# A change to a kernel

A Trainium2 kernel in Tile for eight cores. Each change is traced through the code before it is run; then its result is given, and at the end why.

## The inputs

From the reference program:

~~~python
kernel_name = 'mk_audio_tower_d1_tok_aud1d512_c5a754'
~~~

The reference program's inputs, by name, type and shape, before any split over the cores:

~~~text
x: bfloat16 [64, 80000]
L0_attn_Wk: bfloat16 [512, 32]
L0_attn_bk: bfloat16 [32]
L0_attn_Wq: bfloat16 [512, 32]
L0_attn_bq: bfloat16 [32]
L0_attn_Wv: bfloat16 [512, 512]
L0_attn_bv: bfloat16 [512]
L0_attn_set_weights: bfloat16 [4]
L0_attn_pos_freqs: bfloat16 [8]
L0_attn_Wg: bfloat16 [512, 512]
L0_attn_bg: bfloat16 [512]
L0_attn_pos_weight: bfloat16 [1]
L0_attn_Wo: bfloat16 [512, 512]
L0_attn_bo: bfloat16 [512]
L0_ffn_Wg: bfloat16 [512, 16]
L0_ffn_bg: bfloat16 [16]
L0_ffn_We: bfloat16 [16, 512, 512]
L0_ffn_be: bfloat16 [16, 512]
~~~

## The kernel

This version passes the check below. Lines that stand in the diff are not repeated here, as marked.

~~~python
import numpy as np
import ml_dtypes
import concourse.bass as bass
from concourse import mybir
from concourse.libnrt import PhysicalAddress, logical_to_physical_core_id, get_dma_mask_from_physical
BF = mybir.dt.bfloat16
F32 = mybir.dt.float32
U32 = mybir.dt.uint32
ACT = mybir.ActivationFunctionType
ALU = mybir.AluOpType
ENG = mybir.EngineType
PI = 3.1415925
NTOK = 157
PADT = 160
EPS = 1e-5
def input_shard_spec():
    return {"x": (("core_a", "core_b", "hbm"), None)}
def _consts():
    n = 512
    k = np.arange(n)[:, None].astype(np.float64)
    t = np.arange(n)[None, :].astype(np.float64)
    D = np.cos(np.pi * (2.0 * t + 1.0) * k / (2.0 * n))
    s = np.full((n, 1), np.sqrt(2.0 / n))
    s[0, 0] = np.sqrt(1.0 / n)
    D = (s * D).astype(np.float32).astype(np.float64)
    dbar = D.mean(0)
    Dc = D - dbar[None, :]
    bf = ml_dtypes.bfloat16
    c = {}
    c["dt"] = np.stack([D[0::2, :256].T, D[1::2, :256].T]).astype(np.float32).astype(bf)
    M = np.concatenate([0.5 * (Dc[:, :256] + Dc[:, 511:255:-1]), 0.5 * (Dc[:, :256] - Dc[:, 511:255:-1])], 1)
    c["dc"] = np.ascontiguousarray(M.reshape(4, 128, 4, 8, 16).transpose(3, 1, 0, 2, 4).reshape(8, 128, 256)).astype(np.float32).astype(bf)
    tp = np.arange(128)[:, None]
    tt = np.arange(PADT)[None, :]
    main = (tp <= tt).astype(np.float32)
    p = np.arange(128)
    bd = np.zeros((128, 4, 32), np.float32)
    for q in range(128):
        bd[q, q // 32, q % 32:] = 1.0
    valid = np.zeros((128, 4), np.float32)
    for q in range(128):
        if q % 32 < NTOK - 128:
            valid[q, q // 32] = 1.0
    c["cb"] = np.concatenate([np.eye(128), main, bd.reshape(128, 128), valid, np.ones((128, 1)), np.zeros((128, 3))], 1).astype(np.float32).astype(bf)
    f = np.zeros((128, 16 + 320 + 16), np.float32)
    cosrow = (p % 64) < 32
    f[:, 0] = np.where(cosrow, -1.0, 1.0)
    f[:, 1] = np.where(cosrow, -PI / 2, 0.0)
    f[:, 2] = np.where((p % 16) < 8, 0.25, 0.0)
    sidx = (p % 32) // 8
    for q in range(128):
        f[q, 3 + sidx[q]] = 1.0
        f[q, 7 + q // 32] = 1.0
    f[:, 11] = -0.5
    f[:, 12] = 0.5
    f[:, 16:176] = np.arange(PADT)[None, :]
    f[:, 176:336] = 1.0 / np.sqrt((np.arange(PADT)[None, :] + 1.0) * 8.0)
    f[:, 336:352] = np.arange(16)[None, :]
    c["cf"] = f
    c["dbar"] = dbar.astype(np.float32)[None, :].astype(bf)
    return c
def kernel(tc, ins, outs):
    nc = tc.nc
    out = outs[0]
    x = ins["x"]
    P = {k[3:]: v for k, v in ins.items() if k.startswith("L0_")}
    C = {k: nc.inline_tensor(v, name="c_" + k) for k, v in _consts().items()}
    V, S, G, T = nc.vector, nc.scalar, nc.gpsimd, nc.tensor
    We = P["ffn_We"]
# ... lines 70 to 76 stand in the diff
            return psp.tile([128, 512], F32, name=name, tag="P", bufs=5)
        def pst():
# ... lines 79 to 85 stand in the diff
            e.dma_start(out=xg[g][:, 0:4, :], in_=x[4 * g:4 * g + 4, 0:65536].rearrange("b (p f) -> p b f", f=512))
            for j in range(4):
                e2.dma_start(out=xg[g][32 * j:32 * j + 28, 4, :],
                             in_=x[4 * g + j, 65536:156 * 512].rearrange("(p f) -> p f", f=512))
            e2.dma_start(out=xg[g][28:128:32, 4, 0:128], in_=x[4 * g:4 * g + 4, 156 * 512:80000])
        cb = cst.tile([128, 424], BF, name="cb")
        cf = cst.tile([128, 352], F32, name="cf")
# ... lines 93 to 111 stand in the diff
        nc.sync.dma_start(out=dt[:], in_=C["dt"].rearrange("e (c p) k -> p (e c) k", p=128))
        def bcast(name, vec, n):
            t = cst.tile([128, n], BF, name=name)
            G.dma_start(out=t[:], in_=vec[None, :].to_broadcast([128, n]))
            return t
        bcol = cst.tile([128, 4], BF, name="bcol")
        for i, b in enumerate(("bk", "bk", "bq", "bq")):
            G.dma_start(out=bcol[32 * i:32 * i + 32, 0:1], in_=P["attn_" + b][:, None])
        bgc = cst.tile([128, 4], BF, name="bgc")
        with nc.allow_non_contiguous_dma(reason="small bias"):
            G.dma_start(out=bgc[:], in_=P["attn_bg"].rearrange("(c p) -> p c", p=128))
        fr = cst.tile([128, 1], BF, name="fr")
        for o in (64, 72):
            G.dma_start(out=fr[o:o + 8, :], in_=P["attn_pos_freqs"][:, None])
        bv = bcast("bv", P["attn_bv"], 512)
        bo = bcast("bo", P["attn_bo"], 512)
        sw = bcast("sw", P["attn_set_weights"], 4)
        pw = bcast("pw", P["attn_pos_weight"], 1)
# ... lines 130 to 146 stand in the diff
            dn = wrk.tile(shape, F32, name=nm + "dn")
# ... lines 148 to 175 stand in the diff
        fkq = fkv[:, :, 0:128]
        fv = fkv[:, :, 128:640]
        fg = fgt[:, :, :]
        def fw():
            pk_ = ps("pfk")
            for k in range(4):
                T.matmul(pk_[0:64, 0:64], lhsT=dc[:, k, :], rhs=wkq[:, k, :], start=(k == 0), stop=(k == 3))
            V.tensor_copy(fsl[:, 0:128].rearrange("p (a b n) -> p a b n", a=2, b=2),
                          pk_[0:64, 0:64].rearrange("p (a n) -> p a n", a=2)[:, :, None, :].to_broadcast([64, 2, 2, 32]))
            for n, w in ((128, wv), (640, wg)):
                pp = ps("pf")
# ... lines 187 to 192 stand in the diff
                    cc.remote_dma_broadcast_einops(dst[:], src, remote_sem=cc.sems[n], repeat="R (c p) f -> S (R p) c f", sizes={"c": 4})
                for n, (dst, src) in enumerate(parts):
                    cc.wait_inc(cc.sems[n], 16, acquire=[dst[:]])
        def late_loads():
            V.tensor_copy(wo[0:1, 0, 0:1], fkv[0:1, 0, 0:1])
            nc.sync.dma_start(out=wo[:], in_=wr(P["attn_Wo"]))
        kT = [cst.tile([128, 4, 160], BF, name=f"kT{g}") for g in range(2)]
        qT = [cst.tile([128, 4, 160], BF, name=f"qT{g}") for g in range(2)]
        amat = [cst.tile([128, 5, 160], BF, name=f"amat{g}") for g in range(2)]
        atl = [cst.tile([128, 2, 4, 32], BF, name=f"atl{g}") for g in range(2)]
        def prep():
            frf = cst.tile([128, 1], F32, name="frf")
            V.tensor_copy(frf[64:80, :], fr[64:80, :])
            pf = cst.tile([128, 160], F32, name="pf")
            pr = cst.tile([128, 160], F32, name="pr")
            h = slice(64, 80)
            V.tensor_scalar(pf[h, :], cf[h, 16:176], frf[h, :], cf[h, 2:3], ALU.mult, ALU.add)
            V.tensor_scalar(pr[h, :], pf[h, :], 12582912.0, None, ALU.add)
            V.tensor_scalar(pr[h, :], pr[h, :], 12582912.0, None, ALU.subtract)
            V.tensor_tensor(pf[h, :], pf[h, :], pr[h, :], ALU.subtract)
            pk = cst.tile([128, 160], BF, name="pk")
            S.activation(pk[h, :], pf[h, :], ACT.Sin, scale=2 * PI)
            pq = cst.tile([128, 160], BF, name="pq")
            V.scalar_tensor_tensor(pq[h, :], pk[h, :], cs[h, :], cf[h, 176:336], ALU.mult, ALU.mult)
            pqn = cst.tile([128, 160], BF, name="pqn")
            V.scalar_tensor_tensor(pqn[h, :], pk[h, :], csh[h, :], cf[h, 176:336], ALU.mult, ALU.mult)
            for g in range(2):
                V.tensor_copy(kT[g][h, :, :], pk[h, None, :].to_broadcast([16, 4, 160]))
                V.tensor_copy(qT[g][h, :, :], pqn[h, None, :].to_broadcast([16, 4, 160]))
            pa = ps("pa")
            T.matmul(pa[:, 0:160], lhsT=pk[h, 0:128], rhs=pq[h, :], start=True, stop=True)
            pb = ps("pb")
            pkt = cst.tile([128, 4, 32], BF, name="pkt")
            V.tensor_copy(pkt[h, :, :], pk[h, None, 128:160].to_broadcast([16, 4, 32]))
            T.matmul(pb[:, 0:128], lhsT=pkt[h, :, :].rearrange("p a b -> p (a b)"),
                     rhs=pq[h, None, 128:160].to_broadcast([16, 4, 32]), start=True, stop=True)
            for g in range(2):
                G.tensor_copy(amat[1][:, 4, :], amat[0][:, 4, :]) if g else V.tensor_tensor(amat[g][:, 4, :], pa[:, 0:160], maskm, ALU.mult)
                G.tensor_copy(atl[1][:, 1, :, :], atl[0][:, 1, :, :]) if g else V.tensor_tensor(atl[g][:, 1, :, :].rearrange("p a b -> p (a b)"), pb[:, 0:128], maskbd, ALU.mult)
# ... lines 232 to 238 stand in the diff
        kTt = two([128, 4, 32], "kTt")
        idx = two([128, 4, 8], "idx", U32)
        gate = two([128, 4], "gate", F32)
        gatet = two([128, 2], "gatet", F32)
        r1, s1, nm1, ssq1, mu1 = (two([128, 5], n, F32) for n in ("r1", "s1", "nm1", "ssq1", "mu1"))
        r2, ssq2, sm2, mu2 = (two([128, 6], n, F32) for n in ("r2", "ssq2", "sm2", "mu2"))
# ... lines 245 to 257 stand in the diff
            V.tensor_tensor(var, mu, mu, ALU.mult)
            V.scalar_tensor_tensor(var, ssq, 1.0 / 512, var, ALU.mult, ALU.subtract)
            V.tensor_scalar(var, var, EPS, None, ALU.add)
# ... lines 261 to 293 stand in the diff
            for c in range(4):
                T.matmul(o, lhsT=fkq[:, c, :], rhs=xT[g][:, c, 2 * u:2 * u + 2, :], start=(c == 0), stop=(c == 3))
            t = wrk.tile([128, 320], F32, name="tkq")
            S.activation(t[:], o, ACT.Tanh, bias=bkq[:])
            V.scalar_tensor_tensor(t[:], t[:], cf[:, 0:1], t[:], ALU.mult, ALU.max)
            S.activation(kT[g][0:64, 2 * u:2 * u + 2, :], t[0:64, :].rearrange("p (b t) -> p b t", b=2), ACT.Sin,
                         scale=PI, bias=cf[0:64, 1:2])
            q = wrk.tile([128, 2, 160], BF, name="qraw")
            S.activation(q[64:128, :, :], t[64:128, :].rearrange("p (b t) -> p b t", b=2), ACT.Sin,
                         scale=PI, bias=cf[64:128, 1:2])
            V.tensor_tensor(qT[g][0:64, 2 * u:2 * u + 2, :], q[64:128, :, :],
                            wn[64:128, None, :].to_broadcast([64, 2, 160]), ALU.mult)
        def vval(g, i):
            if vv[g] is None:
                alloc(vv, g, "vv")
            pp = ps("pv")
            for c in range(4):
                T.matmul(pp[:], lhsT=tok(xT[g], xTt[g], c, i), rhs=fv[:, c, :], start=(c == 0), stop=(c == 3))
            V.tensor_tensor(vv[g][:, i, :], pp[:], bv[:], ALU.add)
        def gt(g, u, d):
            if th[g] is None:
                alloc(th, g, "th", (128, 4, 4, 160))
            pp = ps("pg")
            for c in range(4):
                T.matmul(pp[:, 0:320], lhsT=fg[:, c, 128 * d:128 * d + 128], rhs=xT[g][:, c, 2 * u:2 * u + 2, :],
                         start=(c == 0), stop=(c == 3))
            S.activation(th[g][:, d, 2 * u:2 * u + 2, :], pp[:, 0:320].rearrange("p (b t) -> p b t", b=2), ACT.Tanh,
                         scale=0.5, bias=bg2[:, d:d + 1])
        def am(g, u):
            pp = ps("pA")
            for b in range(2):
                T.matmul(pp[:, 160 * b:160 * b + 160], lhsT=kT[g][0:80, 2 * u + b, 0:128], rhs=qT[g][0:80, 2 * u + b, :],
                         start=(b == 0), stop=(b == 1), skip_group_check=True)
            V.tensor_tensor(amat[g][:, 2 * u:2 * u + 2, :], pp[:, 0:320].rearrange("p (b t) -> p b t", b=2),
                            maskm[:, None, :].to_broadcast([128, 2, 160]), ALU.mult)
        def amt(g):
            pp = ps("pAt")
            G.tensor_copy(kTt[g][0:80, :, :], kT[g][0:80, :, 128:160])
            T.matmul(pp[:, 0:128], lhsT=kTt[g][0:80, :, :].rearrange("p a b -> p (a b)"), rhs=qT[g][0:80, :, 128:160], start=True, stop=True)
            V.tensor_tensor(atl[g][:, 0, :, :].rearrange("p a b -> p (a b)"), pp[:, 0:128], maskbd, ALU.mult)
        def hs(g, i):
            if base[g] is None:
                alloc(base, g, "base")
            pp = ps("ph")
            for e in range(2):
# ... lines 339 to 348 stand in the diff
            pp = pst2()
            dsl = slice(128 * d, 128 * d + 128)
            for b in range(2):
                j = 2 * u + b
                T.matmul(pp[:, b, 0:320], lhsT=vv[g][:, j, dsl], rhs=amat[g][:, j:5:4 - j, :], start=True, stop=False,
                         skip_group_check=True)
                T.matmul(pp[:, b, 0:320].rearrange("p (s t) -> p s t", s=2)[:, :, 128:160],
                         lhsT=vv[g][:, 4, dsl], rhs=atl[g][:, :, j, :], start=False, stop=True, skip_group_check=True)
            tm = wrk.tile([128, 2, 160], F32, name="tm")
            V.scalar_tensor_tensor(tm[:], th[g][:, d, 2 * u:2 * u + 2, :], 1.0, pp[:, :, 0:160], ALU.add, ALU.mult)
            V.tensor_tensor(tg[g][:, d, 2 * u:2 * u + 2, :], tm[:], pp[:, :, 160:320], ALU.add)
            G.tensor_copy(tgt[g][:, d, 64 * u:64 * u + 64].rearrange("p (j t) -> p j t", j=2), tg[g][:, d, 2 * u:2 * u + 2, 128:160])
        def rows(g, u):
            return slice(0, 128) if g == 0 else slice(64 * u, 64 * u + 64)
        def wout(g, i, u=0):
            if h1[g] is None:
                alloc(h1, g, "h1")
            pp = ps("po")
            if i < 4:
                q = slice(0, 128)
                k = (1, 2, 4, 5)[i]
                for d in range(4):
                    T.matmul(pp[:], lhsT=tg[g][:, d, i, 0:128], rhs=wo[:, d, :], start=(d == 0), stop=(d == 3))
            else:
                q = rows(g, u)
                k = 3 * u
                for d in range(4):
                    T.matmul(pp[q, :], lhsT=tgt[g][:, d, q], rhs=wo[:, d, :], start=(d == 0), stop=(d == 3),
                             tile_position=(0, q.start))
            V.scalar_tensor_tensor(h1[g][q, i, :], pp[q, :], 1.0, base[g][q, i, :], ALU.mult, ALU.add, accum_out=sm2[g][q, k:k + 1])
            j1 = wrk.tile([128, 512], BF, name="junka", bufs=1)
            S.activation(j1[q, :], h1[g][q, i, :], ACT.Square, accum_out=ssq2[g][q, k:k + 1])
        def stats2(g, u):
            sl = slice(3 * u, 3 * u + 3)
            V.tensor_scalar(mu2[g][:, sl], sm2[g][:, sl], 1.0 / 512, None, ALU.mult)
            var = wrk.tile([128, 6], F32, name="var2")
            rstd(var[:, sl], ssq2[g][:, sl], mu2[g][:, sl], r2[g][:, sl], 3)
        def t2(g, i, u=0):
            if xn[g] is None:
                alloc(xn, g, "xn")
                alloc(xnT, g, "xnT", (128, 5, 4, 128))
            q, k = (slice(0, 128), (1, 2, 4, 5)[i]) if i < 4 else (rows(g, u), 3 * u)
            V.tensor_scalar(xn[g][q, i, :], h1[g][q, i, :], mu2[g][q, k:k + 1], r2[g][q, k:k + 1], ALU.subtract, ALU.mult)
            pt = pst()
            for c in range(4):
                T.transpose(pt[:, c, q], xn[g][q, i, 128 * c:128 * c + 128], ident[q, q])
            S.copy(xnT[g][:, i, :, q], pt[:, :, q])
        def logits(g, u):
            pm = ps("pm")
            j0 = 2 * u
            q = rows(g, u)
            for c in range(4):
                csl = slice(128 * c, 128 * c + 128)
                T.matmul(pm[:, 2 * c:2 * c + 2], lhsT=xn[g][q, 4, csl], rhs=validt[q, j0:j0 + 2], start=(c == 0), stop=False,
                         skip_group_check=True)
            for j in range(2):
                for c in range(4):
                    csl = slice(128 * c, 128 * c + 128)
                    T.matmul(pm[:, 2 * c + j:2 * c + j + 1], lhsT=xn[g][:, j0 + j, csl], rhs=ones, start=False,
                             stop=(j == 1 and c == 3), skip_group_check=True)
            mh = wrk.tile([128, 8], BF, name="mh")
            ml = wrk.tile([128, 8], BF, name="ml")
            V.tensor_copy(mh[:], pm[:, 0:8])
            V.tensor_tensor(ml[:], pm[:, 0:8], mh[:], ALU.subtract)
            pl = ps("pl")
            n = 0
            for j in range(2):
                for m in (mh, ml):
                    for c in range(4):
                        T.matmul(pl[:, 16 * j:16 * j + 16], lhsT=m[:, 2 * c + j:2 * c + j + 1].to_broadcast([128, 128]),
                                 rhs=fwg[:, c, :], start=(n == 0), stop=(n == 15), skip_group_check=True)
                        n += 1
            lg = wrk.tile([128, 2, 16], F32, name="lg")
            V.scalar_tensor_tensor(lg[:], pl[:, 0:32].rearrange("p (a b) -> p a b", a=2), 1.0 / NTOK,
                                   fbg[:, None, :].to_broadcast([128, 2, 16]), ALU.mult, ALU.add)
            mx = wrk.tile([128, 2, 8], F32, name="mx")
            for j in range(2):
                V.max(mx[:, j, :], lg[:, j, :])
                V.max_index(idx[g][:, j0 + j, :], mx[:, j, :], lg[:, j, :])
# ... lines 428 to 437 stand in the diff
            gs = gate[g][:, j0:j0 + 2]
            V.reduce_sum(gs, ex[:], axis=mybir.AxisListType.X)
            V.reciprocal(gs, gs)
            js = slice(0, 4) if g == 0 else slice(j0, j0 + 2)
            if g or u:
                gj = wrk.tile([128, 4], F32, name="gj")
                V.tensor_tensor(gj[:, js], gate[g][:, js], cf[:, 7 + js.start:7 + js.stop], ALU.mult)
                V.reduce_sum(gatet[g][:, u:u + 1], gj[:, js], axis=mybir.AxisListType.X)
        def ff(g, j):
            if ot[g] is None:
                alloc(ot, g, "ot")
# ... lines 449 to 455 stand in the diff
            p = rows(g, u)
            pp = ps("pyt")
            for c in range(5):
                for j in js:
                    q = slice(32 * j, 32 * j + 32)
                    if c < 4:
# ... lines 462 to 473 stand in the diff
                rootp = logical_to_physical_core_id(root, arm.node_id_4, trn_type="TRN2")
                pa_ = PhysicalAddress.from_phys(rootp, node_id=arm.node_id_4)
                m = get_dma_mask_from_physical(arm.pa.phys, rootp)
# ... lines 477 to 490 stand in the diff
                            nc.sync.dma_start(out=ov[4 * g + i, 0:128, 0, :], in_=ot[g][:, i, :])
# ... lines 492 to 504 stand in the diff
            for k, l in enumerate(lists):
                for n, f in enumerate(l):
# ... lines 507 to 524 stand in the diff
        inter([(vval, 0, i) for i in ORD], [(am, 0, 0), (am, 0, 1), (amt, 0)])
        inter([(gt, 0, u, d) for u in range(2) for d in W4])
        inter([(av, 0, u, d) for u in range(2) for d in W4],
              [(kq, 1, u) for u in range(2)] + [(gt, 1, u, d) for u in range(2) for d in W4])
        wout(0, 4)
        wout(0, 0)
        wout(0, 1)
        stats2(0, 0)
        wout(0, 2)
        wout(0, 3)
# ... lines 535 to 575 stand in the diff
~~~

## The check

Each version is built for the chip and then run in the instruction-level simulator with its race detector on. The run must end, and the outputs must be finite and agree with the reference within bounds. A version can fail by a data race, a semaphore race, a deadlock, NaN or inf, wrong values, a read of memory that it has not written, or a refusal by the build. The simulator fills memory that was never written with NaN and refuses most reads of bytes that still belong to an earlier tile. Tile gives a tile its slot at its first write; tiles of one tag take their slots in the order in which the code first writes them, while other ready work may be reordered; a deadlock over slots is found when the kernel is built.

## Change 1, to the kernel above

~~~diff
--- before.py
+++ after.py
@@ -70,7 +70,6 @@
     with tc.sbuf_pool(name="cst", bufs=1) as cst, \
          tc.sbuf_pool(name="wrk", bufs=2) as wrk, \
          tc.sbuf_pool(name="wep", bufs=6) as wep, \
-         tc.tile_pool(name="dram", bufs=1, space=bass.MemoryType.DRAM) as dpool, \
          tc.psum_pool(name="ps", bufs=1) as psp:
         S.preload_act_table_set("silu_and_others")
         def ps(name="ps"):
@@ -79,7 +78,7 @@
             return psp.tile([128, 4, 128], BF, name="pst", tag="A", bufs=1)
         def pst2():
             return psp.tile([128, 2, 512], F32, name="pst2", tag="T", bufs=1)
-        xg = [cst.tile([128, 5, 512], BF, name=f"xg{g}", tag="g5", bufs=18) for g in range(2)]
+        xg = [cst.tile([128, 5, 512], BF, name=f"xg{g}", tag="L", bufs=8) for g in range(2)]
         for g in range(2):
             V.memset(xg[g][:, 4, :], 0.0)
         def load_x(g, e, e2):
@@ -93,19 +92,19 @@
         dbar = cst.tile([128, 512], BF, name="dbarb")
         dc = cst.tile([128, 4, 64], BF, name="dcs")
         dt = cst.tile([128, 4, 256], BF, name="dts")
-        wv = cst.tile([128, 4, 512], BF, name="wv", tag="g5", bufs=18)
-        wg = cst.tile([128, 4, 512], BF, name="wg", tag="g5", bufs=18)
+        wv = cst.tile([128, 4, 512], BF, name="wv", tag="L", bufs=8)
+        wg = cst.tile([128, 4, 512], BF, name="wg", tag="L", bufs=8)
         wo = cst.tile([128, 4, 512], BF, name="wo")
         wkq = cst.tile([128, 4, 64], BF, name="wkq")
         wr = lambda w: w.rearrange("(c p) d -> p c d", p=128)
+        S.dma_start(out=dbar[:], in_=C["dbar"][0:1, :].to_broadcast([128, 512]))
         load_x(0, nc.sync, S)
-        S.dma_start(out=dbar[:], in_=C["dbar"][0:1, :].to_broadcast([128, 512]))
+        nc.sync.dma_start(out=wv[:], in_=wr(P["attn_Wv"]))
+        nc.sync.dma_start(out=wg[:], in_=wr(P["attn_Wg"]))
         pid = nc.sync.partition_id()
         nc.sync.dma_start(out=dc[:].rearrange("p k m -> p (k m)"), in_=C["dc"][bass.ds(pid, 1), :, :].rearrange("e p m -> p (e m)"))
         nc.sync.dma_start(out=wkq[:, :, 0:32], in_=wr(P["attn_Wk"]))
         nc.sync.dma_start(out=wkq[:, :, 32:64], in_=wr(P["attn_Wq"]))
-        nc.sync.dma_start(out=wv[:], in_=wr(P["attn_Wv"]))
-        nc.sync.dma_start(out=wg[:], in_=wr(P["attn_Wg"]))
         nc.sync.dma_start(out=cf[:], in_=C["cf"][:, :])
         nc.sync.dma_start(out=cb[:], in_=C["cb"][:, :])
         load_x(1, nc.sync, nc.sync)
@@ -130,17 +129,13 @@
         fbg = bcast("fbg", P["ffn_bg"], 16)
         fwg = cst.tile([128, 4, 16], BF, name="fwg")
         nc.sync.dma_start(out=fwg[:], in_=wr(P["ffn_Wg"]))
+        bea = cst.tile([16, 512], BF, name="bea")
+        nc.sync.dma_start(out=bea[:], in_=P["ffn_be"][:, :])
         ident = cb[:, 0:128]
         maskm = cb[:, 128:288]
         maskbd = cb[:, 288:416]
         validt = cb[:, 416:420]
         ones = cb[:, 420:421]
-        bkq = cst.tile([128, 1], F32, name="bkq")
-        V.tensor_copy(bkq[:], bcol[:, 0:1])
-        onesr = cst.tile([1, 128], BF, name="onesr")
-        V.memset(onesr[:], 1.0)
-        bg2 = cst.tile([128, 4], F32, name="bg2")
-        V.tensor_scalar(bg2[:], bgc[:], 0.5, None, ALU.mult)
         def exp_neg(dst, z, shape, nm):
             th = wrk.tile(shape, F32, name=nm + "th")
             S.activation(th[:], z, ACT.Tanh, scale=0.5)
@@ -148,28 +143,33 @@
             V.tensor_scalar(dn[:], th[:], -1.0, 1.0, ALU.mult, ALU.add)
             V.reciprocal(dn[:], dn[:])
             V.scalar_tensor_tensor(dst, th[:], 1.0, dn[:], ALU.add, ALU.mult)
+        bkq = cst.tile([128, 1], F32, name="bkq")
+        bg2 = cst.tile([128, 4], F32, name="bg2")
         swf = cst.tile([128, 4], F32, name="swf")
-        V.tensor_copy(swf[:], sw[:])
         swm = cst.tile([128, 1], F32, name="swm")
-        V.reduce_max(swm[:], swf[:], axis=mybir.AxisListType.X)
-        V.tensor_scalar(swf[:], swf[:], swm[:], None, ALU.subtract)
         swe = cst.tile([128, 4], F32, name="swe")
-        exp_neg(swe[:], swf[:], [128, 4], "sw")
         sws = cst.tile([128, 1], F32, name="sws")
-        V.reduce_sum(sws[:], swe[:], axis=mybir.AxisListType.X)
-        V.reciprocal(sws[:], sws[:])
         wsel = cst.tile([128, 1], F32, name="wsel")
         wsj = cst.tile([128, 4], F32, name="wsj")
-        V.tensor_tensor(wsj[:], swe[:], cf[:, 3:7], ALU.mult)
-        V.reduce_sum(wsel[:], wsj[:], axis=mybir.AxisListType.X)
-        V.tensor_scalar(wsel[:], wsel[:], sws[:], 0.5, ALU.mult, ALU.mult)
         wn = cst.tile([128, 160], BF, name="wn")
-        V.tensor_scalar(wn[:], cf[:, 176:336], wsel[:], None, ALU.mult)
         cs = cst.tile([128, 1], F32, name="cs")
-        S.activation(cs[:], pw[:], ACT.Tanh, scale=0.5)
-        V.tensor_scalar(cs[:], cs[:], 0.5, 0.5, ALU.mult, ALU.add)
         csh = cst.tile([128, 1], F32, name="csh")
-        V.tensor_scalar(csh[:], cs[:], -0.5, None, ALU.mult)
+        def prep0():
+            V.tensor_copy(bkq[:], bcol[:, 0:1])
+            V.tensor_scalar(bg2[:], bgc[:], 0.5, None, ALU.mult)
+            V.tensor_copy(swf[:], sw[:])
+            V.reduce_max(swm[:], swf[:], axis=mybir.AxisListType.X)
+            V.tensor_scalar(swf[:], swf[:], swm[:], None, ALU.subtract)
+            exp_neg(swe[:], swf[:], [128, 4], "sw")
+            V.reduce_sum(sws[:], swe[:], axis=mybir.AxisListType.X)
+            V.reciprocal(sws[:], sws[:])
+            V.tensor_tensor(wsj[:], swe[:], cf[:, 3:7], ALU.mult)
+            V.reduce_sum(wsel[:], wsj[:], axis=mybir.AxisListType.X)
+            V.tensor_scalar(wsel[:], wsel[:], sws[:], 0.5, ALU.mult, ALU.mult)
+            V.tensor_scalar(wn[:], cf[:, 176:336], wsel[:], None, ALU.mult)
+            S.activation(cs[:], pw[:], ACT.Tanh, scale=0.5)
+            V.tensor_scalar(cs[:], cs[:], 0.5, 0.5, ALU.mult, ALU.add)
+            V.tensor_scalar(csh[:], cs[:], -0.5, None, ALU.mult)
         fkv = cst.tile([128, 4, 640], BF, name="fkv")
         fgt = cst.tile([128, 4, 512], BF, name="fgt")
         fsl = cst.tile([64, 1152], BF, name="fsl")
@@ -187,6 +187,7 @@
                 for k in range(4):
                     T.matmul(pp[0:64, :], lhsT=dc[:, k, :], rhs=w[:, k, :], start=(k == 0), stop=(k == 3))
                 S.copy(fsl[:, n:n + 512], pp[0:64, :])
+        def bcast_f():
             parts = ((fkv, fsl[:, 0:640]), (fgt, fsl[:, 640:1152]))
             with tc.collective(replica_groups=[list(range(8))], shared_outs=[f[:] for f, _ in parts], sems=2, alternate_barrier_sems=True) as cc:
                 for n, (dst, src) in enumerate(parts):
@@ -232,7 +233,7 @@
         def two(shape, nm, dtype=BF):
             return [cst.tile(shape, dtype, name=f"{nm}{g}") for g in range(2)]
         def big(nm, n=5):
-            return [cst.tile([128, n, 512], BF, name=f"{nm}{g}", tag="g5", bufs=18) for g in range(2)]
+            return [cst.tile([128, n, 512], BF, name=f"{nm}{g}", tag="g5", bufs=11) for g in range(2)]
         xT = two([128, 4, 4, 160], "xT")
         xTt = two([128, 4, 128], "xTt")
         tgt = two([128, 4, 128], "tgt")
@@ -245,13 +246,17 @@
         pmt = two([128, 4], "pmt", F32)
         base, vv, tg, th, h1, xn, xnT, ot = ([None, None] for _ in range(8))
         wes = [[None] * 4, [None] * 4]
-        bes = [[None] * 4, [None] * 4]
-        land = [[dpool.tile([7, 128, 512], BF, name=f"land{g}{i}") for i in range(5)] for g in range(2)]
+        ohT = two([16, 4, 128], "ohT")
+        land = {}
+        def alloc_land(chunks):
+            for ch in chunks:
+                land[ch] = cst.tile([128, 7, 512], BF, name="land%d%d%d" % ch, tag="L", bufs=8)
+            return [land[ch][:] for ch in chunks]
         for g in range(2):
             G.memset(ssq2[g][:], 0.0)
             G.memset(sm2[g][:], 0.0)
         def alloc(lst, g, nm, shape=(128, 5, 512)):
-            lst[g] = cst.tile(list(shape), BF, name=f"{nm}{g}", tag="g5", bufs=18)
+            lst[g] = cst.tile(list(shape), BF, name=f"{nm}{g}", tag="g5", bufs=11)
         def tok(t, tt, c, i):
             return t[:, c, i, 0:128] if i < 4 else tt[:, c, :]
         def rstd(var, ssq, mu, r, n):
@@ -261,33 +266,39 @@
             G.tensor_tensor(r, var, cf[:, 11:12].to_broadcast([128, n]), ALU.pow)
         ORD = (4, 0, 1, 2, 3)
         W4 = range(4)
-        def stats1(g):
-            for i in (4, 0, 1, 2, 3):
-                j1 = wrk.tile([128, 512], BF, name="junka", bufs=1)
-                S.activation(j1[:], xg[g][:, i, :], ACT.Square, accum_out=ssq1[g][:, i:i + 1])
-                j2 = wrk.tile([128, 512], BF, name="junkv", bufs=1)
-                V.scalar_tensor_tensor(j2[:], xg[g][:, i, :], 1.0, dbar[:], ALU.mult, ALU.mult, accum_out=mu1[g][:, i:i + 1])
+        uvs = [cst.tile([128, 5, 512], BF, name=f"uv{g}", tag="L", bufs=8) for g in range(2)]
+        xss = {}
+        def sq(g, i):
+            j1 = wrk.tile([128, 512], BF, name="junka", bufs=1)
+            S.activation(j1[:], xg[g][:, i, :], ACT.Square, accum_out=ssq1[g][:, i:i + 1])
+        def mean1(g, i):
+            j2 = wrk.tile([128, 512], BF, name="junkv", bufs=1)
+            V.scalar_tensor_tensor(j2[:], xg[g][:, i, :], 1.0, dbar[:], ALU.mult, ALU.mult, accum_out=mu1[g][:, i:i + 1])
+        def fold(E, g, i, m):
+            E.tensor_tensor(uvs[g][:, i, 256 * m:256 * m + 256], xg[g][:, i, 0:256], xg[g][:, i, 511:255:-1],
+                            ALU.subtract if m else ALU.add)
+        def r1calc(g):
             var = wrk.tile([128, 5], F32, name="var1")
             rstd(var[:], ssq1[g][:], mu1[g][:], r1[g][:], 5)
+            return var
+        def s1calc(g, var):
             V.tensor_tensor(s1[g][:], var[:], r1[g][:], ALU.mult)
             V.tensor_scalar(s1[g][:], s1[g][:], 1.0, None, ALU.add)
             V.scalar_tensor_tensor(nm1[g][:], mu1[g][:], -1.0, r1[g][:], ALU.mult, ALU.mult)
-        uvs = [cst.tile([128, 5, 512], BF, name=f"uv{g}", tag="g5", bufs=18) for g in range(2)]
-        def fold(g):
-            for i in ORD:
-                V.tensor_tensor(uvs[g][:, i, 0:256], xg[g][:, i, 0:256], xg[g][:, i, 511:255:-1], ALU.add)
-                G.tensor_tensor(uvs[g][:, i, 256:512], xg[g][:, i, 0:256], xg[g][:, i, 511:255:-1], ALU.subtract)
-        def tr(g, i):
-            xs = wrk.tile([128, 512], BF, name="xs", bufs=3)
-            V.tensor_scalar(xs[:], uvs[g][:, i, :], r1[g][:, i:i + 1], None, ALU.mult)
+        def scale(g, i):
+            xss[g, i] = wrk.tile([128, 512], BF, name="xs", bufs=4)
+            V.tensor_scalar(xss[g, i][:], uvs[g][:, i, :], r1[g][:, i:i + 1], None, ALU.mult)
+        def tr(g, i, E):
             pt = pst()
             for c in range(4):
-                T.transpose(pt[:, c, :], xs[:, 128 * c:128 * c + 128], ident)
+                T.transpose(pt[:, c, :], xss[g, i][:, 128 * c:128 * c + 128], ident)
+            f = S.copy if E is S else E.tensor_copy
             if i < 4:
-                (S.copy if g == 0 and i != 1 else V.tensor_copy)(xT[g][:, :, i, 0:128], pt[:])
+                f(xT[g][:, :, i, 0:128], pt[:])
             else:
-                V.tensor_copy(xTt[g][:], pt[:])
-                G.tensor_copy(xT[g][:, :, :, 128:160], xTt[g][:].rearrange("p c (j t) -> p c j t", j=4))
+                f(xTt[g][:], pt[:])
+        def trt(g):
+            G.tensor_copy(xT[g][:, :, :, 128:160], xTt[g][:].rearrange("p c (j t) -> p c j t", j=4))
         def kq(g, u):
             pk_ = ps("pkq")
             o = pk_[:, 0:320]
@@ -339,10 +350,13 @@
                 for c in range(2):
                     T.matmul(pp[:, 256 * e:256 * e + 256], lhsT=tok(xT[g], xTt[g], 2 * e + c, i), rhs=dt[:, 2 * e + c, :],
                              start=(e == 0 and c == 0), stop=(c == 1), skip_group_check=True)
-            bs = wrk.tile([128, 512], BF, name="bs")
+            bs = wrk.tile([128, 512], BF, name="bs", bufs=4)
             S.activation(bs[:].rearrange("p (k e) -> p e k", e=2), pp[:].rearrange("p (e k) -> p e k", e=2), ACT.Identity,
                          scale=s1[g][:, i:i + 1], bias=nm1[g][:, i:i + 1])
-            G.tensor_tensor(base[g][:, i, :], bs[:], bo[:], ALU.add)
+            bss[g, i] = bs
+        bss = {}
+        def hsb(g, i):
+            G.tensor_tensor(base[g][:, i, :], bss[g, i][:], bo[:], ALU.add)
         def av(g, u, d):
             if tg[g] is None:
                 alloc(tg, g, "tg", (128, 4, 4, 160))
@@ -428,10 +442,15 @@
                 iv = nc.sync.value_load(idx[g][0:1, j0 + j, 0:1], min_val=0, max_val=15)
                 w = wep.tile([128, 4, 512], BF, name="we")
                 nc.sync.dma_start(out=w[:], in_=We[bass.ds(iv, 1), :, :].rearrange("e (c p) d -> p (e c) d", p=128))
-                b = wep.tile([1, 512], BF, name="be")
-                nc.sync.dma_start(out=b[:], in_=P["ffn_be"][bass.ds(iv, 1), :])
                 wes[g][j0 + j] = w
-                bes[g][j0 + j] = b
+            ixf = wrk.tile([128, 2, 1], F32, name="ixf")
+            V.tensor_copy(ixf[:], idx[g][:, j0:j0 + 2, 0:1])
+            oh = wrk.tile([128, 2, 16], BF, name="oh")
+            V.tensor_tensor(oh[:], cf[:, None, 336:352].to_broadcast([128, 2, 16]), ixf[:].to_broadcast([128, 2, 16]), ALU.is_equal)
+            po = pst()
+            for j in range(2):
+                T.transpose(po[0:16, j, :], oh[:, j, :], ident)
+            S.copy(ohT[g][:, j0:j0 + 2, :], po[0:16, 0:2, :])
             V.tensor_tensor(lg[:], lg[:], mx[:, :, 0:1].to_broadcast([128, 2, 16]), ALU.subtract)
             ex = wrk.tile([128, 2, 16], F32, name="ex")
             exp_neg(ex[:], lg[:], [128, 2, 16], "eg")
@@ -449,7 +468,7 @@
             pp = ps("py")
             for c in range(4):
                 T.matmul(pp[:], lhsT=xnT[g][:, j, c, :], rhs=wes[g][j][:, c, :], start=(c == 0), stop=False)
-            T.matmul(pp[:], lhsT=onesr[:, :], rhs=bes[g][j][:], start=False, stop=True)
+            T.matmul(pp[:], lhsT=ohT[g][:, j, :], rhs=bea[:], start=False, stop=True)
             V.scalar_tensor_tensor(ot[g][:, j, :], pp[:], gate[g][:, j:j + 1], h1[g][:, j, :], ALU.mult, ALU.add)
         def fft(g, u=1):
             js = range(4) if g == 0 else range(2 * u, 2 * u + 2)
@@ -462,12 +481,10 @@
                         T.matmul(pp[q, :], lhsT=xnT[g][:, 4, c, q], rhs=wes[g][j][:, c, :], start=(c == 0), stop=False,
                                  tile_position=(0, 32 * j))
                     else:
-                        T.matmul(pp[q, :], lhsT=onesr[:, q], rhs=bes[g][j][:], start=False, stop=True, tile_position=(0, 32 * j))
+                        T.matmul(pp[q, :], lhsT=ohT[g][:, j, q], rhs=bea[:], start=False, stop=True, tile_position=(0, 32 * j))
             V.scalar_tensor_tensor(ot[g][p, 4, :], pp[p, :], gatet[g][p, u:u + 1], h1[g][p, 4, :], ALU.mult, ALU.add)
         ov = out.rearrange("(r b) t d -> b t r d", b=8)
-        orr = out.rearrange("(r b) t d -> b r t d", b=8)
-        ort = out.rearrange("(r b) t d -> r b t d", b=8)
-        def send(cc, lst):
+        def send(cc, lst0, lst):
             for arm in tc.SwitchCoreId([ENG.Pool, ENG.SP], n=128):
                 r = arm.logical % 8
                 root = arm.logical - r
@@ -477,14 +494,14 @@
                 if r:
                     for g, i, u in lst:
                         q = slice(0, 128) if i < 4 else rows(g, u)
-                        cc.remote_dma(land[g][i][r - 1, q, :], ot[g][q, i, :], remote_sem=cc.sems[CH.index((g, i, u))], pid=pa_.pnc,
+                        cc.remote_dma(land[g, i, u][q, r - 1, :], ot[g][q, i, :], remote_sem=cc.sems[lst0.index((g, i, u))], pid=pa_.pnc,
                                       routing_id=pa_.rid, dma_engine_mask=m)
                 else:
                     tot = 0
                     for k in range(1, 8):
                         ph = logical_to_physical_core_id(root + k, arm.node_id_4, trn_type="TRN2")
                         tot += bin(get_dma_mask_from_physical(ph, rootp)).count("1")
-                    cc.wait_entry_barrier(synchronizes=[t[:] for l in land for t in l])
+                    cc.wait_entry_barrier(synchronizes=[land[ch][:] for ch in lst0])
                     for g, i, u in lst:
                         js = range(4) if g == 0 else range(2 * u, 2 * u + 2)
                         if i < 4:
@@ -492,13 +509,12 @@
                         else:
                             for j in js:
                                 nc.sync.dma_start(out=ov[4 * g + j, 128:NTOK, 0, :], in_=ot[g][32 * j:32 * j + NTOK - 128, 4, :])
-                        cc.wait_inc(cc.sems[CH.index((g, i, u))], tot, acquire=[land[g][i][:]])
+                        cc.wait_inc(cc.sems[lst0.index((g, i, u))], tot, acquire=[land[g, i, u][:]])
                         if i < 4:
-                            nc.sync.dma_start(out=orr[4 * g + i, 1:8, 0:128, :], in_=land[g][i][:, :, :])
+                            nc.sync.dma_start(out=ov[4 * g + i, 0:128, 1:8, :], in_=land[g, i, u][:])
                         else:
-                            q = slice(js[0], js[-1] + 1)
-                            nc.sync.dma_start(out=ort[1:8, 4 * g + q.start:4 * g + q.stop, 128:NTOK, :],
-                                              in_=land[g][i][:].rearrange("r (j t) d -> r j t d", j=4)[:, q, 0:NTOK - 128, :])
+                            for j in js:
+                                nc.sync.dma_start(out=ov[4 * g + j, 128:NTOK, 1:8, :], in_=land[g, i, u][32 * j:32 * j + NTOK - 128, :, :])
         CH = [(0, 0, 0), (0, 1, 0), (0, 2, 0), (0, 3, 0), (0, 4, 1), (1, 0, 0), (1, 1, 0), (1, 4, 0), (1, 2, 0), (1, 3, 0), (1, 4, 1)]
         def inter(*lists):
             items = []
@@ -507,18 +523,47 @@
                     items.append(((n + 0.5) / len(l), k, f))
             for _, _, f in sorted(items, key=lambda t: t[:2]):
                 f[0](*f[1:])
-        stats1(0)
-        fold(0)
-        fw()
-        for i in ORD:
-            tr(0, i)
-        stats1(1)
-        fold(1)
+        MAIN = range(4)
+        with tc.manual_schedule(engines={ENG.DVE, ENG.Activation, ENG.Pool}):
+            for i in (0, 1, 2, 3, 4):
+                sq(0, i)
+                fold(V, 0, i, 0)
+                fold(G, 0, i, 1)
+            for i in (0, 1, 2, 3, 4):
+                mean1(0, i)
+            v0 = r1calc(0)
+            fw()
+            for i in ORD:
+                scale(0, i)
+            s1calc(0, v0)
+            bcast_f()
+            tr(0, 4, V)
+            trt(0)
+            for i in MAIN:
+                fold(V, 1, i, 0)
+                fold(G, 1, i, 1)
+                tr(0, i, S)
+            for i in MAIN:
+                mean1(1, i)
+                sq(1, i)
+                hs(0, i)
+            fold(V, 1, 4, 0)
+            fold(G, 1, 4, 1)
+            mean1(1, 4)
+            sq(1, 4)
+            hs(0, 4)
+            v1 = r1calc(1)
+            prep0()
+            for i in ORD:
+                scale(1, i)
+            s1calc(1, v1)
+            tr(1, 4, V)
+            trt(1)
+            for i in MAIN:
+                tr(1, i, S if i % 2 else V)
+            for i in ORD:
+                hsb(0, i)
         late_loads()
-        for i in ORD:
-            hs(0, i)
-        for i in ORD:
-            tr(1, i)
         prep()
         for u in range(2):
             kq(0, u)
@@ -535,41 +580,45 @@
         stats2(0, 1)
         inter([(am, 1, 0), (am, 1, 1), (amt, 1)])
         inter([(vval, 1, i) for i in ORD])
-        t2(0, 4)
-        t2(0, 0)
-        t2(0, 1)
-        logits(0, 0)
-        t2(0, 2)
-        t2(0, 3)
-        logits(0, 1)
-        with tc.collective(replica_groups=[list(range(8))], shared_outs=[t[:] for l in land for t in l], sems=11, alternate_barrier_sems=True) as cc:
-            inter([(av, 1, 0, d) for d in W4], [(hs, 1, i) for i in ORD])
-            ff(0, 0)
-            ff(0, 1)
-            wout(1, 4, 0)
-            wout(1, 0)
-            wout(1, 1)
-            stats2(1, 0)
-            send(cc, CH[0:2])
-            inter([(av, 1, 1, d) for d in W4], [(ff, 0, 2), (ff, 0, 3), (fft, 0)])
-            t2(1, 4, 0)
-            t2(1, 0)
-            t2(1, 1)
-            logits(1, 0)
-            send(cc, CH[2:5])
-            wout(1, 4, 1)
-            wout(1, 2)
-            wout(1, 3)
-            stats2(1, 1)
-            ff(1, 0)
-            ff(1, 1)
-            fft(1, 0)
-            t2(1, 4, 1)
-            t2(1, 2)
-            t2(1, 3)
-            logits(1, 1)
-            send(cc, CH[5:8])
-            ff(1, 2)
-            ff(1, 3)
-            fft(1, 1)
-            send(cc, CH[8:11])
+        with tc.manual_schedule(engines={ENG.SP}):
+            t2(0, 4)
+            t2(0, 0)
+            t2(0, 1)
+            logits(0, 0)
+            t2(0, 2)
+            t2(0, 3)
+            logits(0, 1)
+            A = CH[0:8]
+            B = CH[8:11]
+            with tc.collective(replica_groups=[list(range(8))], shared_outs=alloc_land(A), sems=8, alternate_barrier_sems=True) as cc:
+                inter([(av, 1, 0, d) for d in W4], [(hs, 1, i) for i in ORD], [(hsb, 1, i) for i in ORD])
+                ff(0, 0)
+                ff(0, 1)
+                wout(1, 4, 0)
+                wout(1, 0)
+                wout(1, 1)
+                stats2(1, 0)
+                send(cc, A, CH[0:2])
+                inter([(av, 1, 1, d) for d in W4], [(ff, 0, 2), (ff, 0, 3), (fft, 0)])
+                t2(1, 4, 0)
+                t2(1, 0)
+                t2(1, 1)
+                logits(1, 0)
+                send(cc, A, CH[2:5])
+                wout(1, 4, 1)
+                wout(1, 2)
+                wout(1, 3)
+                stats2(1, 1)
+                ff(1, 0)
+                ff(1, 1)
+                fft(1, 0)
+                t2(1, 4, 1)
+                t2(1, 2)
+                t2(1, 3)
+                logits(1, 1)
+                send(cc, A, CH[5:8])
+            with tc.collective(replica_groups=[list(range(8))], shared_outs=alloc_land(B), sems=3, alternate_barrier_sems=True) as cc:
+                ff(1, 2)
+                ff(1, 3)
+                fft(1, 1)
+                send(cc, B, B)
~~~

### Trace

1. Hunks in order.
   - The DRAM pool `dpool` goes.
   - `xg`, `wv`, `wg` move from tag `g5` (18 slots) to tag `L` (8 slots).
   - The loads of `dbar`, `wv`, `wg` move earlier, and `bea` [16, 512] is loaded once.
   - The small preparation becomes `prep0()`; `onesr` goes.
   - `fw()` is split, and its collective becomes `bcast_f()`.
   - `g5` shrinks to 11 slots.
   - `bes` gives way to `ohT`, and `land` becomes SBUF tiles [128, 7, 512] under tag `L`.
   - `stats1`, `fold`, `tr` are split into `sq`, `mean1`, `fold`, `r1calc`, `s1calc`, `scale`, `tr`, `trt`; `xs` gets 4 slots.
   - `hs` is split into `hs` and `hsb`, and `bs` gets 4 slots.
   - `logits` builds a one-hot row and transposes it in a `pst` tile (tag `A`, 1 slot).
   - `ff`, `fft` multiply `ohT` by `bea`.
   - `send` takes a chunk list; the output DMAs read `land` in SBUF.
   - The first phase runs in `tc.manual_schedule` over DVE, Activation and Pool; the last runs in one over SP, with two collectives, A (8 chunks) and B (3).

2. Tag `L`. First writes: `xg0`, `xg1` by memset, `wv`, `wg` by DMA, `uv0`, `uv1` by `fold`: six of eight slots. Collective A needs eight tiles, so six must come back. `xg` is last read in `mean1(1, 4)`/`sq(1, 4)`/`fold`, `wv` and `wg` in `fw()`, `uv1` in `scale(1, 3)`. All precede collective A in the code. B takes three more; A's tiles are read by `nc.sync.dma_start(out=ov...)` in the three `send(cc, A, ...)` calls, before B. No cycle here.

3. Tag `g5`, 11 slots. First writes run `base0`, `vv0`, `th0`, `tg0`/`th1`, `h10`, `vv1`, `xn0`, `xnT0`, `tg1`/`base1`: eleven. `ot0` is twelfth, and `base0` is free after `wout(0, 3)`. `h11` can take `vv0`, `xn1` `th0`, `xnT1` `tg0`; `ot1` can take `th1` after `av(1, 1, 3)`. Closed.

4. One-hot. `idx` (U32) is copied to fp32 `ixf`, compared with `cf[:, 336:352]`, which holds 0 to 15 by `np.arange(16)`. `oh[:, j, :]` is [128, 16], so the transpose lands in `po[0:16, j, :]`, BF16 into a BF16 PSUM tile. `S.copy` fills `ohT[g][:, j0:j0 + 2, :]`. The matmul contracts 16 rows of `ohT` and `bea`. Is `ohT` correct for every token column? The logits are identical on all partitions, since `m` is broadcast over 128 columns, so each column names the same expert. Values agree with the old bias row.

5. Chunks. `land[1, 4, 0]` receives partitions 0 to 63 by `q = rows(1, 0)`; the reads are `32 * j:32 * j + 29` for j = 0, 1. `land[1, 4, 1]` receives 64 to 127 and is read for j = 2, 3. `lst0.index` stays within 0 to 7 for A and 0 to 2 for B. Every byte read is sent.

6. `fold` on xg index 4: the memset and `load_x` fill it. `prep0()` runs before `prep()` and before `kq`, so `cs`, `csh`, `wn`, `bkq`, `bg2` are written before their readers.

7. `xs`, 4 slots. `scale(0, ·)` runs over ORD: 4, 0, 1, 2 take the slots; `scale(0, 3)` is the fifth and needs the slot of (0, 4). Its readers are the transposes of `tr(0, 4, V)` on TensorE, later in the code. Does DVE in order block them? TensorE is not in the manual set. Those transposes need `xss[0, 4]`, `ident` and the first `A` slot; none comes from a DVE instruction behind `scale(0, 3)`. They run, the slot returns, and DVE proceeds. For g = 1 the fifth, `scale(1, 3)`, needs the transposes of `tr(1, 4)`, which need the `A` slot emptied by `S.copy` of `tr(0, 3)`, earlier on ScalarE. This one closes because the release comes from TensorE.

8. `bs`, 4 slots. The lines: `bs = wrk.tile([128, 512], BF, name="bs", bufs=4)`, written by `S.activation(bs[:]...)` in `hs`, read only by `G.tensor_tensor(base[g][:, i, :], bss[g, i][:], bo[:], ALU.add)` in `hsb`. In the manual block `hs(0, i)` runs for `i in MAIN`, giving:
   - `hs(0, 0)`: slot 0
   - `hs(0, 1)`: slot 1
   - `hs(0, 2)`: slot 2
   - `hs(0, 3)`: slot 3
   - `hs(0, 4)`: a fifth tile, which needs one of these four back.

   A slot comes back only when its reader has run: `hsb(0, 0)`, `hsb(0, 1)`, `hsb(0, 2)` or `hsb(0, 3)`.

9. Where do these readers stand? The block ends with `for i in ORD: hsb(0, i)`, and `ORD = (4, 0, 1, 2, 3)`. All five are Pool instructions, and Pool is in `engines={ENG.DVE, ENG.Activation, ENG.Pool}`, so they keep the written order: `hsb(0, 4)`, then 0, 1, 2, 3. With that order fixed, nothing in the block on that engine overtakes a blocked instruction.

10. Can any of the five run? `hsb(0, 4)` reads the tile that the activation of `hs(0, 4)` writes. That activation waits for a `bs` slot. The slot waits for one of `hsb(0, 0)` to `hsb(0, 3)`. Each stands behind `hsb(0, 4)` on Pool. The circle is complete: `hs(0, 4)` to `hsb(0, 0..3)` to `hsb(0, 4)` to `hs(0, 4)`. Is there another way out? No other reader frees `bs`, and no other `bs` tile precedes. ScalarE also stops, with the `S.copy` of `tr(1, 1)` and `tr(1, 3)` behind it. Before the change `hs` did the add at once, so two slots sufficed.

11. The later use inside collective A: `inter` sorts `hs(1, i)` and `hsb(1, i)` by equal fractions with the list number deciding, so each `hsb` follows its `hs`. Harmless there, but reached only after the first phase.

12. SBUF: `L` is 8 × 7168 = 57344 B and `g5` 11 × 5120 = 56320 B, 113664 B against 92160 B before. Other tiles come on top of these two tags; the whole total is not formed here.

13. Weighing: the values, chunks, `L`, `g5` and `xs` hold up on the printed lines. The cycle over `bs` depends on no timing: five tiles live in four slots, with the fifth tile's reader first in Pool's fixed order. A refusal for space is only possible. The forecast is a deadlock over slots, found while the kernel is built.

Verdict before the run: it deadlocks (chance of passing: 6 in 100).

### Result

The version deadlocked.

~~~text
concourse.bass_interp.DeadlockException: Deadlock detected!
Tile land110_1077 (needed by I-1079, InstRemoteDMABroadcastHostgenTriggerAnt from kernel.py::593) is waiting for a slot of tag 'L' of pool 'cst' (bufs=8); only 7 of that tag's slots are held (by land000_1071, land010_1072, land020_1073, land030_1074, land041_1075, land100_1076, uv1_230).
Tile bs_402 (needed by I-403, InstActivation from kernel.py::354) is waiting for a slot of tag 'bs' (without tag= or offset=, a tile's tag is its name) of pool 'wrk' (bufs=4); all of that tag's slots are held by bs_356, bs_367, bs_378, bs_389.
If the tiles on a line above must be live at the same time, raise bufs= for their tag or give some of them another tag.
Core 0, ins I-415, InstActivation from kernel.py::141 deadlocked waiting for instruction I-403, InstActivation from kernel.py::354 to start in instruction I-415
Core 0, ins I-417, InstTensorScalarPtr from kernel.py::143 deadlocked waiting for instruction I-415, InstActivation from kernel.py::141 to complete in instruction I-417
Core 0, ins I-418, InstReciprocal from kernel.py::144 deadlocked waiting for instruction I-417, InstTensorScalarPtr from kernel.py::143 to complete in instruction I-418
Core 0, ins I-419, InstTensorScalarPtr from kernel.py::145 deadlocked waiting for instruction I-418, InstReciprocal from kernel.py::144 to complete in instruction I-419
Core 0, ins I-419, InstTensorScalarPtr from kernel.py::145 deadlocked waiting for instruction I-415, InstActivation from kernel.py::141 to complete in instruction I-419
Core 0, ins I-420, InstTensorReduce from kernel.py::164 deadlocked waiting for instruction I-419, InstTensorScalarPtr from kernel.py::145 to complete in instruction I-420
Core 0, ins I-421, InstReciprocal from kernel.py::165 deadlocked waiting for instruction I-420, InstTensorReduce from kernel.py::164 to complete in instruction I-421
[cut]
~~~

## Trying a fix

Steps 8 to 10 found it: bs_402 is the tile of hs(0, 4), and the four holders are those of hs(0, 0) to hs(0, 3). I-415 and uv1_230 wait behind it. One reader must precede hs(0, 4) on Pool, at no space cost; the cut message shows nothing more.

~~~diff
--- before.py
+++ after.py
@@ -552,4 +552,5 @@
             mean1(1, 4)
             sq(1, 4)
+            hsb(0, 0)
             hs(0, 4)
             v1 = r1calc(1)
@@ -562,5 +563,5 @@
             for i in MAIN:
                 tr(1, i, S if i % 2 else V)
-            for i in ORD:
+            for i in (4, 1, 2, 3):
                 hsb(0, i)
         late_loads()
~~~

hsb(0, 0) now needs only hs(0, 0) and bo, so it frees a slot before hs(0, 4). Reordering only the last loop would fail: trt(1) precedes it on Pool and depends, through prep0() on DVE and ScalarE, on hs(0, 4). Each sum is still made once. No space is added. With scale(1, 3) reached, uv1 should free tag L. The risk is a hidden fault in the two SBUF collectives or a space refusal. Chance of passing: 73 in 100.

The patched version passed the check.

The run confirms a pass in the simulator; the patched version was not run on a chip. The patch cures the fault and keeps `bufs=4`. Pool's `pow` of `r1calc(1)` now stands behind `hsb(0, 0)`. "Needs only hs(0, 0) and bo" omits Pool's earlier work, such as `fold(G, 1, 4, 1)`. "Shows nothing more" is false: `land110_1077` waits too. "Must precede hs(0, 4)" is too strong: before `trt(1)` seems enough.

## Why change 1 failed

A slot returns only when the tile's last use, here its reader, has run, and engines named in `manual_schedule` evidently keep the written order. So the reader that frees the slot may stand behind nothing that depends on the waiting tile. Before the change each `hs` made its own add at once, outside any manual block, so two slots were enough. Why the `land110_1077` line counts only 7 slots held is not stated.

On a chip. The build stops while the instructions are being ordered, so no program exists and nothing reaches a chip.

The trace in hindsight. The forecast was right, and by the reported cause; steps 8 to 10 decided it.

Steps 9, 10 and 13 overlook that `hsb(0, 4)` is not the first Pool instruction to be held: the `G.tensor_copy` of `trt(1)` stands before all five readers and is held through `prep0()`. The circle of step 10 is real, but it is not the only one. The sums of step 12 recount: 8 × 7168 = 57344, 11 × 5120 = 56320, together 113664.

Step 2's "No cycle here" stands: the printed wait on tag `L` names `uv1_230`, likely held because `scale(1, ·)` follows the stopped `prep0()`. Step 9 rests partly on an inference, that `manual_schedule` keeps the written order; the results fit it. Step 12 did not form the whole total. The patched version, with the same `L`, `g5` and `xs`, settles the space question and bears out steps 2, 3 and 7.

To carry over. When a producer and its only reader are split into separate loops under a manual schedule, count the tiles written before the first reader against `bufs`, and check that neither the first reader in its engine's fixed order nor anything ahead of it on that engine depends on the tile that is still waiting for a slot.
